# Rescheduling VectorE and GpSimd work around the last attention batch and the head of the FFN in a raw-Bass gated cross-attention block

A Trainium2 kernel in raw Bass, reviewed for correctness before it was run.

## The reference

~~~python
import numpy as np
import jax
import jax.numpy as jnp
def _softmax(x, axis=-1):
    return jax.nn.softmax(x, axis=axis)
def _gelu(x):
    return jax.nn.gelu(x, approximate=True)
def _silu(x):
    return jax.nn.silu(x)
def _sigmoid(x):
    return jax.nn.sigmoid(x)
def _layernorm(x, axis=-1, eps=1e-05):
    m = jnp.mean(x, axis=axis, keepdims=True)
    v = jnp.var(x, axis=axis, keepdims=True)
    return (x - m) / jnp.sqrt(v + eps)
def _scatter_add(tgt, idx, src, axis=0):
    return tgt.at[idx].add(src)
def _segment_sum(src, seg, n):
    return jax.ops.segment_sum(src, seg, n)
kernel_name = 'mk_flamingo_gated_d1_seqx_r4_825e32'
def setup_inputs(seed: int=0):
    np.random.seed(seed)
    _w = jnp.asarray
    def _rec_inputs():
        import jax
        import jax.numpy as jnp
        _rk = jax.random.key(seed)
        x = 7.22e-05 + 1 * jax.random.normal(jax.random.fold_in(_rk, 1), (4, 512, 512), jnp.float32)
        _lenS = 512 - jax.random.randint(jax.random.fold_in(_rk, 7), (4,), 0, max(1, 512 // 4) + 1, jnp.int32)
        _lenS2 = 512 - jax.random.randint(jax.random.fold_in(_rk, 8), (4,), 0, max(1, 512 // 4) + 1, jnp.int32)
        _ctx_1024P = jax.random.normal(jax.random.fold_in(_rk, 11), (4, 16, 256), jnp.float32)
        _ctx_1024c = jax.random.dirichlet(jax.random.fold_in(_rk, 511), 0.3 * jnp.ones((16,), jnp.float32), (4, 512))
        _ctx_1024t = jnp.einsum('bsk,bkd->bsd', _ctx_1024c, _ctx_1024P)
        _ctx_1024t = _ctx_1024t * jax.lax.rsqrt(jnp.mean(jnp.square(_ctx_1024t)) + 1e-12) * 0.953939
        ctx_1024 = 2.81802e-05 + 1.00001 * (_ctx_1024t + 0.3 * jax.random.normal(jax.random.fold_in(_rk, 611), (4, 512, 256), jnp.float32))
        _g = jax.random.normal(jax.random.fold_in(_rk, 9001), (2, 1), jnp.float32)
        _g = jnp.sign(_g) * jnp.maximum(jnp.abs(_g), 1.0) + (_g == 0) * 1.0
        g_xattn = _g[0]
        g_ffn = _g[1]
        return (x, ctx_1024, g_xattn, g_ffn)
    x, ctx_1024, g_xattn, g_ffn = _rec_inputs()
    def _L0_xattn_setup():
        import jax, jax.numpy as jnp
        import numpy as np
        key = jax.random.key(seed)
        ks = jax.random.split(key, 6)
        B, L, N, C, D = (8, 128, 512, 256, 128)
        return {'teacher_logits': jax.random.normal(ks[0], (B, L, N), dtype=jnp.float32), 'teacher_features': jax.random.normal(ks[1], (B, N, C), dtype=jnp.float32), 'Wq': jax.random.normal(ks[2], (D, C), dtype=jnp.float32) * (1.0 / np.sqrt(C)), 'bq': jnp.zeros((D,), dtype=jnp.float32), 'Wk': jax.random.normal(ks[3], (D, C), dtype=jnp.float32) * (1.0 / np.sqrt(C)), 'bk': jnp.zeros((D,), dtype=jnp.float32)}
    _L0_xattn_all = _L0_xattn_setup()
    _L0_xattn_in = {k: v for k, v in _L0_xattn_all.items() if k in ('Wq', 'bq', 'Wk', 'bk')}
    del _L0_xattn_all
    def _L0_ffn_setup():
        import jax, jax.numpy as jnp
        import numpy as np
        D_MODEL = 512
        D_EXPERT = 2048
        EPS = 1e-08
        def ternary_quant(w):
            scale = jnp.mean(jnp.abs(w)) + EPS
            q = jnp.clip(jnp.round(w / scale), -1.0, 1.0) * scale
            return w + jax.lax.stop_gradient(q - w)
        key = jax.random.key(seed)
        k_x, k_up, k_gate, k_down = jax.random.split(key, 4)
        std_in = 1.0 / np.sqrt(D_MODEL)
        std_exp = 1.0 / np.sqrt(D_EXPERT)
        return {'x': jax.random.normal(k_x, (4, 512, D_MODEL), dtype=jnp.float32), 'W_up': jax.random.normal(k_up, (D_EXPERT, D_MODEL), dtype=jnp.float32) * std_in, 'W_gate': jax.random.normal(k_gate, (D_EXPERT, D_MODEL), dtype=jnp.float32) * std_in, 'W_down': jax.random.normal(k_down, (D_MODEL, D_EXPERT), dtype=jnp.float32) * std_exp}
    _L0_ffn_all = _L0_ffn_setup()
    _L0_ffn_in = {k: v for k, v in _L0_ffn_all.items() if k in ('W_up', 'W_gate', 'W_down')}
    del _L0_ffn_all
    return {'x': x, 'ctx_1024': ctx_1024, 'g_xattn': g_xattn, 'g_ffn': g_ffn, 'L0_xattn_Wq': _L0_xattn_in['Wq'], 'L0_xattn_bq': _L0_xattn_in['bq'], 'L0_xattn_Wk': _L0_xattn_in['Wk'], 'L0_xattn_bk': _L0_xattn_in['bk'], 'L0_ffn_W_up': _L0_ffn_in['W_up'], 'L0_ffn_W_gate': _L0_ffn_in['W_gate'], 'L0_ffn_W_down': _L0_ffn_in['W_down']}
def reference(x, ctx_1024, g_xattn, g_ffn, L0_xattn_Wq, L0_xattn_bq, L0_xattn_Wk, L0_xattn_bk, L0_ffn_W_up, L0_ffn_W_gate, L0_ffn_W_down):
    import jax
    import jax.numpy as jnp
    def _L0_xattn_ref(teacher_logits, teacher_features, Wq, bq, Wk, bk):
        import jax, jax.numpy as jnp
        import numpy as np
        query = jnp.einsum('bnc,dc->bnd', teacher_features, Wq) + bq
        key = jnp.einsum('bnc,dc->bnd', teacher_features, Wk) + bk
        energy = jnp.einsum('bnd,bmd->bnm', query, key)
        attention = jax.nn.softmax(energy, axis=-1)
        x_m = jnp.einsum('bln,bmn->blm', teacher_logits, attention)
        return x_m
    def _L0_ffn_ref(x, W_up, W_gate, W_down):
        import jax, jax.numpy as jnp
        import numpy as np
        D_MODEL = 512
        D_EXPERT = 2048
        EPS = 1e-08
        def ternary_quant(w):
            scale = jnp.mean(jnp.abs(w)) + EPS
            q = jnp.clip(jnp.round(w / scale), -1.0, 1.0) * scale
            return w + jax.lax.stop_gradient(q - w)
        wu = ternary_quant(W_up)
        wg = ternary_quant(W_gate)
        wd = ternary_quant(W_down)
        up = jnp.einsum('bsd,ed->bse', x, wu)
        gate = jnp.einsum('bsd,ed->bse', x, wg)
        hidden = jax.nn.silu(up) * gate
        return jnp.einsum('bse,de->bsd', hidden, wd)
    x = x + jnp.tanh(g_xattn[0]) * _L0_xattn_ref(_layernorm(x, axis=-1), ctx_1024, L0_xattn_Wq, L0_xattn_bq, L0_xattn_Wk, L0_xattn_bk)
    x = x + jnp.tanh(g_ffn[0]) * _L0_ffn_ref(_layernorm(x, axis=-1), L0_ffn_W_up, L0_ffn_W_gate, L0_ffn_W_down)
    return x
_drawn_inputs = setup_inputs
def setup_inputs(seed=0):
    import zlib
    import numpy as np
    out = dict(_drawn_inputs(seed))
    spreads = {'L0_xattn_bq': (0.0, 0.1), 'L0_xattn_bk': (0.0, 0.1)}
    factors = {}
    for name, (base, spread) in spreads.items():
        noise = np.random.default_rng([zlib.crc32(name.encode()), seed]).standard_normal(out[name].shape)
        drawn = base * np.exp(spread * noise) if base else spread * noise
        out[name] = jnp.asarray(drawn.astype(out[name].dtype))
    for name, factor in factors.items():
        out[name] = (out[name] * factor).astype(out[name].dtype)
    return out
~~~

## The kernel before

This version passed the check below.

~~~python
from contextlib import ExitStack
import concourse.bass as bass
from concourse import mybir
def gated_block_kernel(nc, x, xT, ctxT, wqkT, bqk, gates, wugT, wdT, out):
    F32, F16, BF16 = mybir.dt.float32, mybir.dt.float16, mybir.dt.bfloat16
    ALU, ACT, AX = mybir.AluOpType, mybir.ActivationFunctionType, mybir.AxisListType
    ds = bass.ds
    P = 128
    NB, ROWS, DM = x.shape
    NC = ctxT.shape[2]
    KD = DM // P
    NT = ROWS // P
    NE = wdT.shape[1]
    WCOLS = NE * KD * P
    NABS = 4
    ACOLS = WCOLS // NABS
    TCH = WCOLS // (2 * NT)
    LN_EPS, Q_EPS = 1e-5, 1e-8
    XS = 2.0 ** 10
    HS = 2.0 ** -3
    assert (NB, NT, KD, NE) == (4, 4, 4, 16) and DM * XS * XS < 65504.0 ** 2 and DM * DM * HS < 65504.0
    stack = ExitStack()
    with stack:
        def sb(name, shape, dt=F32):
            return stack.enter_context(nc.sbuf_tensor(name, shape, dt))
        def sem(name):
            return stack.enter_context(nc.semaphore(name))
        x_sb = sb("x_sb", [P, NB * NT * DM])
        xt_sb = sb("xt_sb", [P, NT, KD, P])
        xh = sb("xh", [P, NB * KD * ROWS], F16)
        xl = sb("xl", [P, NB * KD * ROWS], F16)
        w_st = sb("w_st", [P, 2 * WCOLS])
        t_ug = sb("t_ug", [P, 2 * WCOLS], BF16)
        NCTX, NQK, NAT = NC * ROWS, ROWS, KD * ROWS
        shared = sb("shared", [P, NCTX + 2 * NQK + 2 * NAT + 2 * DM])
        o = 0
        ctx_sb = shared[:, o:o + NCTX]; o += NCTX
        q_sb = shared[:, o:o + NQK]; o += NQK
        k_sb = shared[:, o:o + NQK]; o += NQK
        AT0 = o; o += 2 * NAT
        p_sb = [shared[:, o + j * DM:o + (j + 1) * DM] for j in range(2)]
        t_d = shared[:, 0:WCOLS // 2].bitcast(BF16)
        o = AT0 + NAT
        a_sb = [shared[:, o + j * ROWS:o + (j + 1) * ROWS] for j in range(2)]; o += 2 * ROWS
        h_sb = [shared[:, o + j * ROWS:o + (j + 1) * ROWS] for j in range(2)]; o += 2 * ROWS
        hh = [shared[:, o + j * ROWS // 2:o + (j + 1) * ROWS // 2].bitcast(F16) for j in range(2)]; o += ROWS
        hl = [shared[:, o + j * ROWS // 2:o + (j + 1) * ROWS // 2].bitcast(F16) for j in range(2)]; o += ROWS
        x2n = [sb(f"x2n{j}", [P, DM]) for j in range(2)]
        below = sb("below", [P, TCH], BF16)
        wqk = sb("wqk", [P, NC, 2, P])
        bqk_sb = sb("bqk_sb", [P, 2])
        gate_sb = sb("gate_sb", [P, 2])
        tanh_sb = sb("tanh_sb", [P, 2])
        warm = sb("warm", [P, 2])
        ident = sb("ident", [P, P])
        mhalf = sb("mhalf", [P, 1])
        mone = sb("mone", [P, 1])
        nmax = sb("nmax", [P, NT])
        zsum = sb("zsum", [P, NT])
        rz = sb("rz", [P, NT])
        st1, mv1 = sb("st1", [P, NT, 6]), sb("mv1", [P, NT, 2])
        st2, mv2 = sb("st2", [P, NT, 6]), sb("mv2", [P, NT, 2])
        ve1, r1, tr1, km1 = (sb(n, [P, NT]) for n in ("ve1", "r1", "tr1", "km1"))
        ve2, r2 = sb("ve2", [P, NT]), sb("r2", [P, NT])
        wabs_all = sb("wabs", [P, 3 * 2 * NT])
        wabs = wabs_all[:, :].rearrange("p (m c) -> p m c", m=3)
        wabs_gate = wabs[:, 1, :]
        wred = sb("wred", [P, 3, 8])
        scale = sb("scale", [P, 3])
        thr = sb("thr", [P, 3])
        nthr = sb("nthr", [P, 3])
        su = sb("su", [P, 1])
        kap0, kap = sb("kap0", [P, 1]), sb("kap", [P, 1])
        c0, c1, c_out = sb("c0", [P, 1]), sb("c1", [P, 1]), sb("c_out", [P, 1])
        bank = [stack.enter_context(nc.psum_tensor(f"bank{j}", [P, 512], F32)) for j in range(8)]
        ps_q, ps_k = bank[0], bank[1]
        ps_e = bank[2:4]
        ps_x = bank[4:6]
        ps_pt, ps_x2t = bank[6], bank[7]
        ps_up, ps_gate = [bank[0], bank[2]], [bank[1], bank[3]]
        ps_o = bank[4:8]
        d_qk, d_gate, d_ctx, d_x, d_out = (sem(n) for n in ("d_qk", "d_gate", "d_ctx", "d_x", "d_out"))
        d_xt = [sem(f"d_xt{i}") for i in range(NT)]
        d_w = [[sem(f"d_w{m}{c}") for c in range(NABS)] for m in range(3)]
        s_id, s_const, s_tanh, s_abs, s_red, s_thr, s_coef = (
            sem(n) for n in ("s_id", "s_const", "s_tanh", "s_abs", "s_red", "s_thr", "s_coef"))
        s_proj, s_e, s_pt, s_xm, s_x2t = (sem(n) for n in ("s_proj", "s_e", "s_pt", "s_xm", "s_x2t"))
        s_qk, s_exp, s_at, s_y, s_xh = (sem(n) for n in ("s_qk", "s_exp", "s_at", "s_y", "s_xh"))
        s_max, s_rz, s_pn, s_bs, s_ln1, s_x1, s_ln2, s_x2n, s_xl = (
            sem(n) for n in ("s_max", "s_rz", "s_pn", "s_bs", "s_ln1", "s_x1", "s_ln2", "s_x2n", "s_xl"))
        s_below, s_below_d, s_tug, s_td = (sem(n) for n in ("s_below", "s_below_d", "s_tug", "s_td"))
        s_pool, s_r1, s_r2 = sem("s_pool"), sem("s_r1"), sem("s_r2")
        s_up, s_gt, s_dn, s_bank = (sem(n) for n in ("s_up", "s_gt", "s_dn", "s_bank"))
        s_a, s_hh, s_h, s_hl, s_out = (sem(n) for n in ("s_a", "s_hh", "s_h", "s_hl", "s_out"))
        def x_tile(b, i):
            return x_sb[:, ds(b * (NT * DM) + i * DM, DM)]
        def at_batch(b):
            return shared[:, ds((b % 2) * NAT + AT0, NAT)].rearrange("p (k m) -> p k m", k=KD)
        def ln_batch(t, b):
            return t[:, ds(b * (KD * ROWS), KD * ROWS)].rearrange("p (k t) -> p k t", k=KD)
        def begins(b, i):
            return isinstance(b, int) and b == 0 and i >= 2
        def e_bank(b, i):
            return (ps_x if begins(b, i) else ps_e)[i % 2][:, :]
        def p_rows(b, i):
            return shared[:, AT0 + NAT + (i % 2) * DM:AT0 + NAT + (i % 2 + 1) * DM] if begins(b, i) else p_sb[i % 2]
        def hold(eng, s, value):
            eng.wait_ge(s, value)
            eng.nop(nofuse=True)
        block = stack.enter_context(nc.Block())
        @block.sync
        def _(sp):
            sp.dma_start(wqk[:, :, :, :], wqkT).then_inc(d_qk, 16)
            sp.dma_start(bqk_sb[:, :], bqk).then_inc(d_qk, 16)
            def load_ctx(b):
                sp.dma_start(ctx_sb, ctxT[ds(b, 1)].rearrange("b p c r -> p (b c r)")).then_inc(d_ctx, 16)
            def load_xt(b, i):
                sp.dma_start(xt_sb[:, i, :, :],
                             xT[ds(b, 1), i].rearrange("b p k t -> p (b k) t")).then_inc(d_xt[i], 16)
            load_ctx(0)
            sp.dma_start(gate_sb[:, :], gates).then_inc(d_gate, 16)
            for i in range(NT):
                load_xt(0, i)
            for c in range(NABS):
                if c == 1:
                    sp.wait_ge(s_proj, 2)
                    load_ctx(1)
                sp.dma_start(w_st[:, c * ACOLS:(c + 1) * ACOLS],
                             wugT[0][:, c * ACOLS:(c + 1) * ACOLS]).then_inc(d_w[0][c], 16)
            for c in range(NABS):
                sp.dma_start(w_st[:, WCOLS + c * ACOLS:WCOLS + (c + 1) * ACOLS],
                             wugT[1][:, c * ACOLS:(c + 1) * ACOLS]).then_inc(d_w[1][c], 16)
            with sp.Fori(0, NB - 2) as b:
                sp.wait_ge(s_proj, b * 2 + 4)
                load_ctx(b + 2)
                for i in range(NT):
                    sp.wait_ge(s_xm, b * NT + i + 1)
                    load_xt(b + 1, i)
            def load_down(c):
                sp.wait_ge(s_tug, 2 * c + 2)
                sp.dma_start(w_st[:, c * ACOLS:(c + 1) * ACOLS],
                             wdT.rearrange("p e n -> p (e n)")[:, c * ACOLS:(c + 1) * ACOLS]).then_inc(d_w[2][c], 16)
            load_down(0)
            load_down(1)
            for i in range(NT):
                sp.wait_ge(s_xm, (NB - 2) * NT + i + 1)
                load_xt(NB - 1, i)
                if i == 2:
                    load_down(2)
            load_down(3)
            with sp.Fori(0, NB) as b:
                for j in range(NT):
                    sp.wait_ge(s_out, b * NT + j + 1)
                    sp.dma_start(out[ds(b, 1), j * P:(j + 1) * P, :].rearrange("b p n -> p (b n)"),
                                 x_tile(b, j)).then_inc(d_out, 16)
            sp.wait_ge(d_out, 16 * NB * NT)
        @block.gpsimd
        def _(pool):
            def load_x(b):
                if b > 0:
                    pool.wait_ge(d_x, 16 * b)
                pool.dma_start(x_sb[:, b * NT * DM:(b + 1) * NT * DM].rearrange("p (i n) -> p i n", i=NT),
                               x[b].rearrange("(i p) n -> p i n", p=P)).then_inc(d_x, 16)
            pool.memset(ident[:, :], 0.0).then_inc(s_id, 1)
            pool.memset(mhalf[:, :], -0.5).then_inc(s_const, 1)
            pool.memset(mone[:, :], -1.0).then_inc(s_const, 1)
            pool.wait_ge(s_id, 1)
            pool.affine_select(out=ident[:, :], in_=ident[:, :], compare_op=ALU.not_equal, fill=1.0, base=0,
                               pattern=[[-1, P]], channel_multiplier=1).then_inc(s_id, 1)
            pool.wait_ge(d_qk, 32)
            load_x(0)
            reds = [0]
            def red(ins):
                reds[0] += 1
                ins.then_inc(s_red, 1)
                pool.wait_ge(s_red, reds[0])
            def weight_scale(m):
                pool.wait_ge(s_abs, (NABS, NABS + 2 * NT, 2 * NABS + 2 * NT)[m])
                if m == 1:
                    red(pool.tensor_tensor(wred[:, m, 0:4], wabs[:, m, 0:4], wabs[:, m, 4:8], ALU.add))
                four = wred[:, m, 0:4] if m == 1 else wabs[:, m, 0:4]
                red(pool.tensor_tensor(wred[:, m, 4:6], four[:, 0:2], four[:, 2:4], ALU.add))
                red(pool.tensor_tensor(wred[:, m, 6:7], wred[:, m, 4:5], wred[:, m, 5:6], ALU.add))
                red(pool.partition_all_reduce(wred[:, m, 7:8], wred[:, m, 6:7], P, bass.bass_isa.ReduceOp.add))
                red(pool.tensor_scalar(scale[:, m:m + 1], wred[:, m, 7:8], 1.0 / (P * WCOLS), Q_EPS, ALU.mult, ALU.add))
                red(pool.tensor_scalar(thr[:, m:m + 1], scale[:, m:m + 1], 0.5, 0.0, ALU.mult, ALU.add))
                pool.tensor_scalar(nthr[:, m:m + 1], scale[:, m:m + 1], -0.5, 0.0, ALU.mult, ALU.add).then_inc(s_thr, 1)
            def rstd1(b, i):
                n = 3 * i if isinstance(b, int) and b == 0 and i < 2 else (b * NT + i) * 5 - 2
                hold(pool, s_ln1, b * NT + i + 1)
                pool.tensor_scalar(ve1[:, i:i + 1], mv1[:, i, 1:2], LN_EPS, 1.0, ALU.add, ALU.mult).then_inc(s_pool, 1)
                hold(pool, s_pool, n + 1)
                pool.tensor_tensor(r1[:, i:i + 1], ve1[:, i:i + 1], mhalf[:, :], ALU.pow).then_inc(s_pool, 1)
                hold(pool, s_pool, n + 2)
                pool.tensor_tensor(tr1[:, i:i + 1], r1[:, i:i + 1], tanh_sb[:, 0:1], ALU.mult).then_inc(s_pool, 1)
                hold(pool, s_pool, n + 3)
                pool.tensor_scalar(km1[:, i:i + 1], mv1[:, i, 0:1], tr1[:, i:i + 1], -1.0, ALU.mult, ALU.mult)\
                    .then_inc(s_r1, 1)
            def rstd2(b, i, final=False):
                n = (b * NT + i) * 5 + 6 - (3 if final else 0)
                hold(pool, s_ln2, b * NT + i + 1)
                pool.tensor_scalar(ve2[:, i:i + 1], mv2[:, i, 1:2], LN_EPS, XS ** -2, ALU.add, ALU.mult)\
                    .then_inc(s_pool, 1)
                hold(pool, s_pool, n + 1)
                pool.tensor_tensor(r2[:, i:i + 1], ve2[:, i:i + 1], mhalf[:, :], ALU.pow).then_inc(s_pool, 1)
                hold(pool, s_pool, n + 2)
                pool.nop().then_inc(s_r2, 1)
            pool.wait_ge(s_tanh, 1)
            pool.wait_ge(s_const, 2)
            rstd1(0, 0)
            rstd1(0, 1)
            load_x(1)
            def attention(b, first=False, last=False):
                for i in range(NT):
                    rstd2(b, i, final=last and i == NT - 1)
                    if i + 2 < NT:
                        rstd1(b, i + 2)
                    elif not last:
                        rstd1(b + 1, i + 2 - NT)
                    if first and i == 1:
                        load_x(2)
                    if last and i == 0:
                        weight_scale(1)
                if first:
                    load_x(3)
                    weight_scale(0)
                    red(pool.tensor_scalar(kap0[:, :], scale[:, 0:1], XS / HS, 0.0, ALU.mult, ALU.add))
                    red(pool.tensor_tensor(kap[:, :], kap0[:, :], mone[:, :], ALU.pow))
                    pool.tensor_scalar(su[:, :], scale[:, 0:1], 1.0 / XS, 0.0, ALU.mult, ALU.add).then_inc(s_coef, 1)
                if last:
                    weight_scale(2)
            attention(0, first=True)
            with pool.Fori(1, NB - 1) as b:
                attention(b)
            attention(NB - 1, last=True)
            red(pool.tensor_tensor(c0[:, :], scale[:, 0:1], scale[:, 1:2], ALU.mult))
            red(pool.tensor_scalar(c1[:, :], scale[:, 2:3], c0[:, :], 1.0 / HS, ALU.mult, ALU.mult))
            pool.tensor_tensor(c_out[:, :], c1[:, :], tanh_sb[:, 1:2], ALU.mult).then_inc(s_coef, 1)
        @block.tensor
        def _(pe):
            def project(b, m):
                if m == 0:
                    pe.wait_ge(d_ctx, (b + 1) * 16)
                for c in range(NC):
                    last = pe.matmul((ps_q, ps_k)[m][:, :], wqk[:, c, m, :], ctx_sb[:, c * ROWS:(c + 1) * ROWS],
                                     start=(c == 0), stop=(c == NC - 1))
                last.then_inc(s_proj, 1)
            def energy(b, i):
                if i == 0:
                    pe.wait_ge(s_qk, b * 2 + 2)
                if i >= 2 and not begins(b, i):
                    pe.wait_ge(s_exp, b * NT + i - 1)
                pe.matmul(e_bank(b, i), q_sb[:, i * P:(i + 1) * P], k_sb, start=True, stop=True).then_inc(s_e, 1)
            def transpose_p(b, i):
                pe.wait_ge(s_pn, b * NT + i + 1)
                pe.wait_ge(s_at, b * NT + i)
                for k in range(KD):
                    last = pe.transpose(ps_pt[:, k * P:(k + 1) * P], p_rows(b, i)[:, k * P:(k + 1) * P], ident[:, :])
                last.then_inc(s_pt, 1)
            def mix(b, i):
                if i == 0:
                    pe.wait_ge(s_at, b * NT + NT)
                pe.wait_ge(d_xt[i], (b + 1) * 16)
                if not (isinstance(b, int) and b * NT + i < 2):
                    pe.wait_ge(s_x1, b * NT + i - 1)
                at = at_batch(b)
                for k in range(KD):
                    last = pe.matmul(ps_x[i % 2][:, :], xt_sb[:, i, k, :], at[:, k, :],
                                     start=(k == 0), stop=(k == KD - 1))
                last.then_inc(s_xm, 1)
            def transpose_x(g, i):
                pe.wait_ge(s_x2n, g + 1)
                pe.wait_ge(s_xl, g)
                for k in range(KD):
                    last = pe.transpose(ps_x2t[:, k * P:(k + 1) * P], x2n[i % 2][:, k * P:(k + 1) * P], ident[:, :])
                last.then_inc(s_x2t, 1)
            pe.wait_ge(d_qk, 32)
            pe.wait_ge(s_id, 2)
            project(0, 0)
            project(0, 1)
            for i in range(NT):
                energy(0, i)
            for i in range(NT - 1):
                if i == NT - 2:
                    project(1, 0)
                transpose_p(0, i)
            def attention(b, first=False, last=False):
                if not (first or last):
                    project(b + 1, 0)
                if not (first or last):
                    transpose_x(b * NT - 2, NT - 2)
                transpose_p(b, NT - 1)
                if not last:
                    project(b + 1, 1)
                for i in range(NT):
                    if not last and i == NT - 1:
                        transpose_p(b + 1, NT - 2)
                    mix(b, i)
                    if last:
                        transpose_x(b * NT + i - 2, (i - 2) % NT)
                    if not last:
                        if i == 0:
                            energy(b + 1, 0)
                            energy(b + 1, 1)
                        elif i < NT - 1:
                            transpose_p(b + 1, i - 1)
                        if i in (1, 2):
                            energy(b + 1, i + 1)
                    if not last and not (first and i == 0) and i < NT - 1:
                        transpose_x(b * NT + i - 1, i - 1)
            attention(0, first=True)
            with pe.Fori(1, NB - 1) as b:
                attention(b)
            attention(NB - 1, last=True)
            def up_gate(b, e, par, free=True, head=False, between=None):
                if free:
                    pe.wait_ge(s_h, b * NE + e - 1)
                hi, lo = ln_batch(xh, b), ln_batch(xl, b)
                for m, (ps, done) in enumerate(((ps_up, s_up), (ps_gate, s_gt))):
                    if head and m == 1:
                        pe.wait_ge(s_tug, e + (WCOLS // TCH + 1))
                    for k in range(KD):
                        w = t_ug[:, ds(e * (KD * P) + (m * WCOLS + k * P), P)]
                        pe.matmul(ps[par][:, :], w, hi[:, k, :], start=(k == 0), stop=False)
                        last = pe.matmul(ps[par][:, :], w, lo[:, k, :], start=False, stop=(k == KD - 1))
                    last.then_inc(done, 1)
                    if m == 0 and between:
                        between()
            def down(b, e, par, first=False, last=False, head=False):
                if head:
                    pe.wait_ge(s_td, e + 1)
                pe.wait_ge(s_hl, b * NE + e + 1)
                w = t_d[:, ds(e * DM, DM)]
                for j in range(NT):
                    if first and not head:
                        pe.wait_ge(s_out, b * NT + j - (NT - 1))
                    pe.matmul(ps_o[j][:, :], hh[par][:, j * P:(j + 1) * P], w, start=first, stop=False)
                    ins = pe.matmul(ps_o[j][:, :], hl[par][:, j * P:(j + 1) * P], w, start=False, stop=last)
                    if last:
                        ins.then_inc(s_bank, 1)
                    elif j == NT - 1:
                        ins.then_inc(s_dn, 1)
            def ffn(b, head=False, tail=False):
                up_gate(b, 1, 1, free=not head, head=head,
                        between=(lambda: transpose_x(NB * NT - 1, NT - 1)) if head else None)
                down(b, 0, 0, first=True, head=head)
                with pe.Fori(1, NE // 2) as r:
                    up_gate(b, r * 2, 0, head=head)
                    down(b, r * 2 - 1, 1, head=head)
                    up_gate(b, r * 2 + 1, 1, head=head)
                    down(b, r * 2, 0, head=head)
                if not tail:
                    up_gate(b + 1, 0, 0)
                down(b, NE - 1, 1, last=True, head=head)
            up_gate(0, 0, 0, free=False, head=True)
            transpose_x(NB * NT - 2, NT - 2)
            ffn(0, head=True)
            with pe.Fori(1, NB - 1) as b:
                ffn(b)
            ffn(NB - 1, tail=True)
        @block.scalar
        def _(act):
            def sum_abs(m, c):
                act.wait_ge(d_w[m][c], 16)
                cols = slice(c * ACOLS, (c + 1) * ACOLS)
                junk = (t_d if m == 2 else t_ug)[:, cols]
                act.activation(junk, w_st[:, cols], ACT.Abs, accum_out=wabs[:, m, c:c + 1]).then_inc(s_abs, 1)
            def sum_abs_gate(chunk):
                cols = ds(chunk * TCH + WCOLS, TCH)
                act.activation(t_ug[:, cols], w_st[:, cols], ACT.Abs,
                               accum_out=wabs_gate[:, ds(chunk, 1)]).then_inc(s_abs, 1)
            def bias_qk(b, m):
                if m == 0 and not (isinstance(b, int) and b == 0):
                    act.wait_ge(s_e, b * NT)
                act.wait_ge(s_proj, b * 2 + m + 1)
                act.activation((q_sb, k_sb)[m], (ps_q, ps_k)[m][:, :], ACT.Identity,
                               bias=bqk_sb[:, m:m + 1]).then_inc(s_qk, 1)
            def exp_row(b, i):
                if not (isinstance(b, int) and b == 0):
                    act.wait_ge(s_pt, b * NT + i - 1)
                act.wait_ge(s_max, b * NT + i + 1)
                act.activation(p_rows(b, i), e_bank(b, i), ACT.Exp, bias=nmax[:, i:i + 1],
                               accum_out=zsum[:, i:i + 1]).then_inc(s_exp, 1)
            def norm_p(b, i):
                act.wait_ge(s_rz, b * NT + i + 1)
                act.activation(p_rows(b, i), p_rows(b, i), ACT.Copy, scale=rz[:, i:i + 1]).then_inc(s_pn, 1)
            def copy_at(b, i):
                act.wait_ge(s_pt, b * NT + i + 1)
                act.activation(at_batch(b)[:, :, i * P:(i + 1) * P],
                               ps_pt[:, :].rearrange("p (k m) -> p k m", k=KD), ACT.Copy).then_inc(s_at, 1)
            def shift_x(b, i):
                act.wait_ge(s_r1, b * NT + i + 1)
                act.activation(x_tile(b, i), x_tile(b, i), ACT.Identity, bias=km1[:, i:i + 1]).then_inc(s_y, 1)
            def high_x(b, i, g):
                act.wait_ge(s_x2t, g + 1)
                act.activation(ln_batch(xh, b)[:, :, i * P:(i + 1) * P],
                               ps_x2t[:, :].rearrange("p (k t) -> p k t", k=KD), ACT.Copy).then_inc(s_xh, 1)
            act.wait_ge(d_gate, 16)
            act.activation(tanh_sb[:, :], gate_sb[:, :], ACT.Tanh).then_inc(s_tanh, 1)
            act.wait_ge(d_qk, 32)
            bias_qk(0, 0)
            bias_qk(0, 1)
            for i in range(NT):
                exp_row(0, i)
                if i > 0:
                    norm_p(0, i - 1)
            copy_at(0, 0)
            norm_p(0, NT - 1)
            for i in range(1, NT - 1):
                copy_at(0, i)
            def attention(b, first=False, last=False):
                if not last:
                    bias_qk(b + 1, 0)
                if not (first or last):
                    high_x(b - 1, NT - 2, b * NT - 2)
                copy_at(b, NT - 1)
                shift_x(b, 0)
                if last:
                    act.activation(warm[:, :], tanh_sb[:, :], ACT.Silu)
                else:
                    bias_qk(b + 1, 1)
                if first:
                    sum_abs(0, 0)
                    sum_abs(0, 1)
                elif not last:
                    sum_abs_gate(b * NT - NT)
                    sum_abs_gate(b * NT + (1 - NT))
                for i in range(NT):
                    if not last and i == NT - 1:
                        copy_at(b + 1, NT - 2)
                        norm_p(b + 1, NT - 1)
                    if last:
                        high_x(b if i > 1 else b - 1, (i - 2) % NT, b * NT + i - 2)
                    elif i == 0:
                        exp_row(b + 1, 0)
                        exp_row(b + 1, 1)
                        if not first:
                            high_x(b - 1, NT - 1, b * NT - 1)
                        norm_p(b + 1, 0)
                        norm_p(b + 1, 1)
                    elif i < NT - 1:
                        copy_at(b + 1, i - 1)
                        exp_row(b + 1, i + 1)
                        high_x(b, i - 1, b * NT + i - 1)
                        if i == 1:
                            norm_p(b + 1, 2)
                    if i < NT - 1:
                        shift_x(b, i + 1)
                    if first and i in (0, 3):
                        sum_abs(0, 2 + (i > 0))
                    elif first:
                        pass
                    elif last:
                        sum_abs(2, i)
                    elif i < 2:
                        sum_abs_gate(b * NT + (i + 2 - NT))
            attention(0, first=True)
            for c in range(NABS):
                act.wait_ge(d_w[1][c], 16)
            with act.Fori(1, NB - 1) as b:
                attention(b)
            attention(NB - 1, last=True)
            high_x(NB - 1, NT - 2, NB * NT - 2)
            def silu(b, e, par, head=False):
                act.wait_ge(s_up, b * NE + e + 1)
                if not head:
                    act.wait_ge(s_h, b * NE + e - 1)
                act.activation(a_sb[par], ps_up[par][:, :], ACT.Silu, scale=su[:, :]).then_inc(s_a, 1)
            def high_h(b, e, par, head=False):
                act.wait_ge(s_h, b * NE + e + 1)
                if isinstance(e, int) and e == 1 and not head:
                    act.wait_ge(s_bank, b * NT)
                elif isinstance(e, int) and e == 0 and not head:
                    act.wait_ge(s_dn, b * (NE - 1))
                elif not isinstance(e, int):
                    act.wait_ge(s_dn, b * (NE - 1) + e - 1)
                act.activation(hh[par], h_sb[par], ACT.Copy).then_inc(s_hh, 1)
            def ffn(b, head=False):
                for e in range(2):
                    silu(b, e, e, head)
                    if head and e == 0:
                        high_x(NB - 1, NT - 1, NB * NT - 1)
                    high_h(b, e, e, head)
                with act.Fori(1, NE // 2) as r:
                    for e in range(2):
                        silu(b, r * 2 + e, e)
                        high_h(b, r * 2 + e, e)
            act.wait_ge(s_coef, 1)
            ffn(0, head=True)
            with act.Fori(1, NB) as b:
                ffn(b)
        @block.vector
        def _(dve):
            def row_max(b, i):
                dve.wait_ge(s_e, b * NT + i + 1)
                dve.tensor_reduce(nmax[:, i:i + 1], e_bank(b, i), AX.X, ALU.max, negate=True).then_inc(s_max, 1)
            def row_rsum(b, i):
                hold(dve, s_exp, b * NT + i + 1)
                dve.reciprocal(rz[:, i:i + 1], zsum[:, i:i + 1]).then_inc(s_rz, 1)
            def stats1(b, i):
                if i == 0:
                    hold(dve, d_x, (b + 1) * 16)
                dve.bn_stats(st1[:, i, :], x_tile(b, i)).then_inc(s_bs, 1)
            def aggregate1(b, i):
                early = isinstance(b, int) and b == 0 and i < 2
                hold(dve, s_bs, i + 1 if early else (b * NT + i) * 2)
                dve.bn_aggr(mv1[:, i, :], st1[:, i, :]).then_inc(s_ln1, 1)
            def make_x1(b, i):
                dve.wait_ge(s_y, b * NT + i + 1)
                hold(dve, s_xm, b * NT + i + 1)
                dve.scalar_tensor_tensor(x_tile(b, i), ps_x[i % 2][:, :], tr1[:, i:i + 1], x_tile(b, i),
                                         ALU.mult, ALU.add).then_inc(s_x1, 1)
            def stats2(b, i):
                hold(dve, s_x1, b * NT + i + 1)
                dve.bn_stats(st2[:, i, :], x_tile(b, i)).then_inc(s_bs, 1)
            def aggregate2(b, i, n):
                hold(dve, s_bs, n)
                dve.bn_aggr(mv2[:, i, :], st2[:, i, :]).then_inc(s_ln2, 1)
            def norm_x1(b, i):
                if not (isinstance(b, int) and b * NT + i < 2):
                    dve.wait_ge(s_x2t, b * NT + i - 1)
                hold(dve, s_r2, b * NT + i + 1)
                dve.tensor_scalar(x2n[i % 2][:, :], x_tile(b, i), mv2[:, i, 0:1], r2[:, i:i + 1],
                                  ALU.subtract, ALU.mult).then_inc(s_x2n, 1)
            def low_x(b, i, g):
                hold(dve, s_xh, g + 1)
                cols = slice(i * P, (i + 1) * P)
                dve.tensor_tensor(ln_batch(xl, b)[:, :, cols], ps_x2t[:, :].rearrange("p (k t) -> p k t", k=KD),
                                  ln_batch(xh, b)[:, :, cols], ALU.subtract).then_inc(s_xl, 1)
            def is_below(at, n, m, tmp, done):
                dve.tensor_scalar(tmp, w_st[:, ds(at, n)], nthr[:, m:m + 1], None, ALU.is_lt).then_inc(done, 1)
            def is_above_less(dst, at, n, m, tmp, done):
                dve.scalar_tensor_tensor(dst, w_st[:, ds(at, n)], thr[:, m:m + 1], tmp,
                                         ALU.is_gt, ALU.subtract).then_inc(done, 1)
            def up_below(chunk):
                is_below(chunk * TCH, TCH, 0, below[:, :], s_below)
            def up_ternary(chunk):
                hold(dve, s_below, chunk + 1)
                is_above_less(t_ug[:, ds(chunk * TCH, TCH)], chunk * TCH, TCH, 0, below[:, :], s_tug)
            def ternary_gate(e):
                hold(dve, s_tug, e + WCOLS // TCH)
                is_below(e * DM + WCOLS, DM, 1, below[:, 0:DM], s_below)
                hold(dve, s_below, e + WCOLS // TCH + 1)
                is_above_less(t_ug[:, ds(e * DM + WCOLS, DM)], e * DM + WCOLS, DM, 1, below[:, 0:DM], s_tug)
            def ternary_down(e):
                is_below(e * DM, DM, 2, below[:, DM:2 * DM], s_below_d)
                hold(dve, s_below_d, e + 1)
                is_above_less(t_d[:, ds(e * DM, DM)], e * DM, DM, 2, below[:, DM:2 * DM], s_td)
            row_max(0, 0)
            for i in range(NT):
                if i + 1 < NT:
                    row_max(0, i + 1)
                row_rsum(0, i)
            for i in range(2):
                stats1(0, i)
                aggregate1(0, i)
            def attention(b, first=False, last=False):
                for i in range(NT):
                    nb, ni = (b, i + 2) if i + 2 < NT else (b + 1, i + 2 - NT)
                    more = not (last and i + 2 >= NT)
                    if i == 0 and not (first or last):
                        low_x(b - 1, NT - 2, b * NT - 2)
                    make_x1(b, i)
                    if not last and i == 0:
                        row_max(b + 1, 0)
                    if not last and i < NT - 1:
                        row_max(b + 1, i + 1)
                    stats2(b, i)
                    if more:
                        stats1(nb, ni)
                    aggregate2(b, i, NB * NT * 2 if last and i == NT - 1 else (b * NT + i) * 2 + 3)
                    if more:
                        aggregate1(nb, ni)
                    if not last and i == 0:
                        row_rsum(b + 1, 0)
                    if not last and i < NT - 1:
                        row_rsum(b + 1, i + 1)
                    if last:
                        low_x(b if i > 1 else b - 1, (i - 2) % NT, b * NT + i - 2)
                    if not last and 0 < i < NT - 1:
                        low_x(b, i - 1, b * NT + i - 1)
                    if i == 0 and not (first or last):
                        low_x(b - 1, NT - 1, b * NT - 1)
                    if not (first or last):
                        up_below(b * NT + (i - NT))
                    norm_x1(b, i)
                    if not (first or last):
                        up_ternary(b * NT + (i - NT))
                    if last and i in (1, 2):
                        if i == 1:
                            dve.wait_ge(s_thr, 2)
                        ternary_gate(i - 1)
            attention(0, first=True)
            dve.wait_ge(s_thr, 1)
            with dve.Fori(1, NB - 1) as b:
                attention(b)
            attention(NB - 1, last=True)
            low_x(NB - 1, NT - 2, NB * NT - 2)
            def make_h(b, e, par, head=False):
                if not head:
                    dve.wait_ge(s_hh, b * NE + e - 1)
                dve.wait_ge(s_gt, b * NE + e + 1)
                hold(dve, s_a, b * NE + e + 1)
                dve.scalar_tensor_tensor(h_sb[par], a_sb[par], kap[:, :], ps_gate[par][:, :],
                                         ALU.mult, ALU.mult).then_inc(s_h, 1)
            def low_h(b, e, par):
                hold(dve, s_hh, b * NE + e + 1)
                dve.tensor_tensor(hl[par], h_sb[par], hh[par], ALU.subtract).then_inc(s_hl, 1)
            def ffn(b, head=False):
                def pair(e0, end=False):
                    for j in range(2):
                        e = e0 + j
                        make_h(b, e, j, head and isinstance(e0, int) and e0 == 0)
                        if head and isinstance(e, int) and e == 0:
                            low_x(NB - 1, NT - 1, NB * NT - 1)
                        low_h(b, e, j)
                        if head and not (end and j == 1):
                            ternary_down(e + 1)
                        if head and not end:
                            ternary_gate(e + 2)
                pair(0)
                with dve.Fori(1, NE // 2 - 1) as r:
                    pair(r * 2)
                pair(NE - 2, end=True)
                for j in range(NT):
                    hold(dve, s_bank, b * NT + j + 1)
                    if head and j == 0:
                        dve.wait_ge(s_coef, 2)
                    dve.scalar_tensor_tensor(x_tile(b, j), ps_o[j][:, :], c_out[:, :], x_tile(b, j),
                                             ALU.mult, ALU.add).then_inc(s_out, 1)
            dve.wait_ge(s_thr, 3)
            ternary_down(0)
            ffn(0, head=True)
            with dve.Fori(1, NB) as b:
                ffn(b)
def kernel(x, ctx_1024, g_xattn, g_ffn, L0_xattn_Wq, L0_xattn_bq, L0_xattn_Wk, L0_xattn_bk,
           L0_ffn_W_up, L0_ffn_W_gate, L0_ffn_W_down):
    import numpy as np
    import concourse.bacc as bacc
    from concourse.bass_utils import run_bass_kernel_spmd
    P = 128
    f = np.ascontiguousarray
    x, ctx = np.asarray(x), np.asarray(ctx_1024)
    NB, T, D = x.shape
    C = ctx.shape[2]
    E = L0_ffn_W_up.shape[0]
    def in_chunks(w):
        return np.asarray(w).reshape(E // P, P, D // P, P).transpose(3, 0, 2, 1).reshape(P, -1)
    wqk = np.stack([np.asarray(L0_xattn_Wq).T, np.asarray(L0_xattn_Wk).T], 1)
    arrays = {
        "x": f(x),
        "xT": f(x.reshape(NB, T // P, P, D // P, P).transpose(0, 1, 4, 3, 2)),
        "ctxT": f(ctx.reshape(NB, T, C // P, P).transpose(0, 3, 2, 1)),
        "wqkT": f(wqk.reshape(C // P, P, 2, P).transpose(1, 0, 2, 3)),
        "bqk": f(np.stack([np.asarray(L0_xattn_bq), np.asarray(L0_xattn_bk)], 1)),
        "gates": f(np.broadcast_to(np.stack([np.asarray(g_xattn)[0], np.asarray(g_ffn)[0]])[None, :], (P, 2))),
        "wugT": f(np.stack([in_chunks(L0_ffn_W_up), in_chunks(L0_ffn_W_gate)])),
        "wdT": f(np.asarray(L0_ffn_W_down).T.reshape(E // P, P, D).transpose(1, 0, 2)),
    }
    nc = bacc.Bacc("TRN2", target_bir_lowering=False, num_devices=1)
    aps = [nc.dram_tensor(f"in_{n}", a.shape, mybir.dt.from_np(a.dtype), kind="ExternalInput").ap()
           for n, a in arrays.items()]
    out = nc.dram_tensor("out", (NB, T, D), mybir.dt.float32, kind="ExternalOutput").ap()
    gated_block_kernel(nc, *aps, out)
    r = run_bass_kernel_spmd(nc, [{f"in_{n}": a for n, a in arrays.items()}], core_ids=[0])
    return r.results[0]["out"]
~~~

## The change

The change shortens the critical path where attention hands over to the FFN. GpSimd computes the gate-weight scale at the start of the last attention batch. VectorE fills its waits there with the `low_x` residuals and the gate ternarisation, placed ahead of `norm_x1`. At the head of the FFN, the first `make_h` no longer waits behind `ternary_down(0)`, and `low_h(0,0)` is issued before the last `low_x` so that TensorE can start the first down projection sooner.

~~~diff
--- before.py
+++ after.py
@@ -210,18 +210,18 @@
             rstd1(0, 0)
             rstd1(0, 1)
             load_x(1)
             def attention(b, first=False, last=False):
+                if last:
+                    weight_scale(1)
                 for i in range(NT):
                     rstd2(b, i, final=last and i == NT - 1)
                     if i + 2 < NT:
                         rstd1(b, i + 2)
                     elif not last:
                         rstd1(b + 1, i + 2 - NT)
                     if first and i == 1:
                         load_x(2)
-                    if last and i == 0:
-                        weight_scale(1)
                 if first:
                     load_x(3)
                     weight_scale(0)
                     red(pool.tensor_scalar(kap0[:, :], scale[:, 0:1], XS / HS, 0.0, ALU.mult, ALU.add))
@@ -565,32 +565,36 @@
                         row_max(b + 1, 0)
                     if not last and i < NT - 1:
                         row_max(b + 1, i + 1)
                     stats2(b, i)
-                    if more:
+                    if last and i < 2:
+                        low_x(b - 1, i + NT - 2, b * NT + i - 2)
+                    elif more:
                         stats1(nb, ni)
                     aggregate2(b, i, NB * NT * 2 if last and i == NT - 1 else (b * NT + i) * 2 + 3)
+                    if last and i < 2:
+                        stats1(nb, ni)
                     if more:
                         aggregate1(nb, ni)
                     if not last and i == 0:
                         row_rsum(b + 1, 0)
                     if not last and i < NT - 1:
                         row_rsum(b + 1, i + 1)
-                    if last:
-                        low_x(b if i > 1 else b - 1, (i - 2) % NT, b * NT + i - 2)
+                    if last and i > 1:
+                        low_x(b, i - 2, b * NT + i - 2)
                     if not last and 0 < i < NT - 1:
                         low_x(b, i - 1, b * NT + i - 1)
                     if i == 0 and not (first or last):
                         low_x(b - 1, NT - 1, b * NT - 1)
                     if not (first or last):
                         up_below(b * NT + (i - NT))
+                    if last and i == 1:
+                        dve.wait_ge(s_thr, 2)
+                    if last and i in (1, 3):
+                        ternary_gate(i // 2)
                     norm_x1(b, i)
                     if not (first or last):
                         up_ternary(b * NT + (i - NT))
-                    if last and i in (1, 2):
-                        if i == 1:
-                            dve.wait_ge(s_thr, 2)
-                        ternary_gate(i - 1)
             attention(0, first=True)
             dve.wait_ge(s_thr, 1)
             with dve.Fori(1, NB - 1) as b:
                 attention(b)
@@ -611,10 +615,13 @@
                     for j in range(2):
                         e = e0 + j
                         make_h(b, e, j, head and isinstance(e0, int) and e0 == 0)
                         if head and isinstance(e, int) and e == 0:
+                            dve.wait_ge(s_thr, 3)
+                            ternary_down(0)
+                        low_h(b, e, j)
+                        if head and isinstance(e, int) and e == 0:
                             low_x(NB - 1, NT - 1, NB * NT - 1)
-                        low_h(b, e, j)
                         if head and not (end and j == 1):
                             ternary_down(e + 1)
                         if head and not end:
                             ternary_gate(e + 2)
@@ -627,10 +634,8 @@
                     if head and j == 0:
                         dve.wait_ge(s_coef, 2)
                     dve.scalar_tensor_tensor(x_tile(b, j), ps_o[j][:, :], c_out[:, :], x_tile(b, j),
                                              ALU.mult, ALU.add).then_inc(s_out, 1)
-            dve.wait_ge(s_thr, 3)
-            ternary_down(0)
             ffn(0, head=True)
             with dve.Fori(1, NB) as b:
                 ffn(b)
 def kernel(x, ctx_1024, g_xattn, g_ffn, L0_xattn_Wq, L0_xattn_bq, L0_xattn_Wk, L0_xattn_bk,
~~~

## The check

The check is the build for the chip, then a run in the instruction-level simulator with its race detector on. The run must end, and the outputs must be finite and agree with the reference within bounds. The ways it can end:

A. it passes
B. a data race: two accesses to the same memory (SBUF, PSUM or DRAM) that nothing orders, a PSUM bank conflict among them
C. a semaphore race: a wait that different increments can meet, or an increment or clear that is not ordered with a wait and can change what the wait sees
D. deadlock or hang: instructions wait on each other for ever, whether the build finds the cycle, the simulator stops, or the run times out
E. NaN or inf turns up in an output or on the way
F. wrong values: finite, but they differ from the reference by more than the check allows
G. a read of memory that was never written or still holds another tile's data, or an access out of bounds
H. the build refuses the kernel: no space, an operand or instruction that the hardware rules do not allow, or a check of the builder such as low-precision accumulation
I. the chip stops the program with an error

## The review, before the run

**`s_bs` counts.** Before the last batch 26 statistics have run.
- At i=0, `stats2` makes 27, `aggregate2` waits for 27, the moved `stats1` makes 28 and `aggregate1` waits for 28.
- At i=1 the same steps give 29, 29, 30, 30.
- At i=2 the count and wait are 31, and at i=3 they are 32. Safe.

**GpSimd `weight_scale(1)` moved first.**
- It waits `s_abs >= 12`, which is 4 up sums plus 8 gate chunks. ScalarE issues the last of these in batch 2 at i=1, and nothing before it needs GpSimd's batch 3. No cycle.
- The `reds` order is unchanged, and the `s_pool` bases (76 and 78 at the end) still match.

**`low_x` in the last batch.** The g values 10, 11, 12, 13 keep their order, then 14. Each needs `s_xh >= g+1` from `high_x`, which needs `transpose_x(g)`, which needs `s_xl >= g` and `s_x2n >= g+1`. All are met by earlier work, so there is no deadlock.

**`ternary_gate`.** Gate 0 (i=1) waits `s_thr >= 2` and `s_tug >= 8`. Gate 1 moves to i=3 and brings `s_tug` to 10. TensorE needs 9 and 10 in `up_gate(0,0)` and `up_gate(0,1)`. Both arrive without depending on those matmuls.

**`ternary_down(0)` after `make_h(0,0)`.** `s_thr >= 3` follows from `s_abs >= 16`, which ScalarE reaches before `silu`. TensorE needs `s_td >= 1` only in `down(0,0)`. No cycle.

**`low_h(0,0)` before `low_x(3,3,15)`.** `low_h` needs `high_h(0,0)`, which stands behind `high_x(15)` on ScalarE, which needs `transpose_x(15)`, which needs `s_xl >= 15`. That count is already there, so it does not hang. The PSUM aliasing is the trouble.
- `ps_x2t = bank[7]`, and `ps_o = bank[4:8]`, so `ps_o[3]` is the same bank.
- `low_x(NB - 1, NT - 1, ...)` reads all 512 columns of `ps_x2t` on VectorE.
- `down(0, 0, 0, first=True, head=True)` writes `ps_o[3][:, :]` with `start=first` on TensorE.
- TensorE waits only for `s_td >= 1` and `s_hl >= 1`. The line `if first and not head: pe.wait_ge(s_out, ...)` is skipped at the head, and nothing after `transpose_x(15)` waits for `s_xl >= 16`.
- In the old order `low_x(15)` stood before `low_h(0,0)` on VectorE, so `s_hl >= 1` implied that bank 7 had been read.
- In the new order `ternary_down(0)` and `low_h(0,0)` both precede `low_x(15)`. Both of TensorE's waits can be met while that read is pending or running.

No other chain closes this. `s_xh >= 16` orders only ScalarE's read of the bank. The matmuls for j=0..2 come first and probably leave about a microsecond, so the values may well come out right. That is timing, not ordering. The Trainium skill's PSUM page says that a TensorE write and a VectorE access on one bank and quadrant must be guarded by a semaphore, because the hardware does not arbitrate.

**Second weak spot: `below[:, DM:2*DM]`.** `ternary_down(1)` rewrites it after `ternary_down(0)` reads it, with only `low_h` and `low_x` between. Previously `s_h`, then `s_hh`, ordered the two. Now only VectorE program order does, and that is probably enough for a write after a read.

**Shapes, dtypes, numerics.** Every moved call keeps its arguments, and nothing new is read unwritten.

The place that deserves the least trust is the swap of `low_h` and `low_x(15)`, against `down(0,0)` writing bank 7.

Chances: A 6%, B 87%, C 2%, D 2%, E 0.5%, F 1%, G 0.5%, H 0.5%, I 0.5%.

Forecast: B

## The result

The version failed with a data race.

~~~text
RaceCondition: Single-core race (core 0)
WRITE(below) without proper synchronization with prior op READ(below) which is DVE instruction #166, but this WRITE is only synchronized with DVE instructions through #165.
Prior Instruction I-2714 : DVE TensorScalarPtr out=[dt.bfloat16@shared_set:[[14336, 128], [1, 512]]] in=[dt.float32@w_st_set:[[16384, 128], [1, 512]], dt.float32@thr_set+2:[[3, 128], [1, 1]], dt.bfloat16@below_set+512:[[1024, 128], [1, 512]]] op0=AluOpType.is_gt reverse0=False op1=AluOpType.subtract reverse1=False apply_transpose=False is_tensor_scalar_addr=False is_scalar_tensor_tensor=True is_tensor_tensor_scan=False negate_second_output=False  update:S[s_td]++1
Current Instruction I-2721 : DVE TensorScalarPtr out=[dt.bfloat16@below_set+512:[[1024, 128], [1, 512]]] in=[dt.float32@w_st_set+512:[[16384, 128], [1, 512]], dt.float32@nthr_set+2:[[3, 128], [1, 1]]] op0=AluOpType.is_lt reverse0=False op1=AluOpType.bypass reverse1=False apply_transpose=False is_tensor_scalar_addr=False is_scalar_tensor_tensor=False is_tensor_tensor_scan=False negate_second_output=False  update:S[s_below_d]++1
~~~

## The repair

A later version passed the same check. Against the failing version:

~~~diff
--- before.py
+++ after.py
@@ -334,6 +334,8 @@
                 for j in range(NT):
                     if first and not head:
                         pe.wait_ge(s_out, b * NT + j - (NT - 1))
+                    if first and head and j == NT - 1:
+                        pe.wait_ge(s_xl, NB * NT)
                     pe.matmul(ps_o[j][:, :], hh[par][:, j * P:(j + 1) * P], w, start=first, stop=False)
                     ins = pe.matmul(ps_o[j][:, :], hl[par][:, j * P:(j + 1) * P], w, start=False, stop=last)
                     if last:
@@ -543,6 +545,8 @@
                 hold(dve, s_below, e + WCOLS // TCH + 1)
                 is_above_less(t_ug[:, ds(e * DM + WCOLS, DM)], e * DM + WCOLS, DM, 1, below[:, 0:DM], s_tug)
             def ternary_down(e):
+                if isinstance(e, int) and e == 1:
+                    hold(dve, s_td, 1)
                 is_below(e * DM, DM, 2, below[:, DM:2 * DM], s_below_d)
                 hold(dve, s_below_d, e + 1)
                 is_above_less(t_d[:, ds(e * DM, DM)], e * DM, DM, 2, below[:, DM:2 * DM], s_td)
~~~

## Which parts matter

Each of these was run through the same check:

- only the part of the repair at lines 337 to 337 (from `pe.matmul(ps_o[j][:, :], hh[par][:, j * P:(j + 1) * P], w, start=first`) of the failing version: failed with a data race, as before
- only the part of the repair at lines 546 to 546 (from `is_below(e * DM, DM, 2, below[:, DM:2 * DM], s_below_d)`) of the failing version: failed with a data race ("PsumBankConflict: PSUM bank conflict (core 0): PE WRITE(bank7) and the earlier DVE READ(bank7) both use PSUM bank 7, partitions 0-31, and nothing orders them: the earlier instruction is DVE instruction #168 and engine PE is only synchronized with DVE instructions through #167. Two engines may not access one 2048-byte PSUM bank within the same 32-partition quadrant at the same time, reads included and whether or not their bytes overlap (here partitions 0-127 on DVE and 0-127 on PE): the bank is one single-ported RAM per partition and the hardware does not")

## Why

The reordering opened two separate races. The runs of the repair's parts show that each one fails the check alone.

**The reported race: `below[:, DM:2 * DM]`.** Every `ternary_down(e)` uses the same half of `below` as scratch: `is_below` writes it, then `is_above_less` reads it. The prior instruction reads `below_set+512`, writes `shared_set` from its start (`t_d`) and updates `s_td`, so it is the second half of `ternary_down(0)`. The current one reads `w_st_set+512`, writes `below_set+512` and updates `s_below_d`, so it is the first half of `ternary_down(1)`.

VectorE's data instructions can be counted over all trips, without the nops:

- prelude 12;
- first batch 34;
- two middle batches of 44;
- last batch 28;
- `low_x` 14: 1.

That is 163. Then follow `make_h(0,0)` as #164, `ternary_down(0)` as #165 and #166, `low_h(0,0)` as #167, `low_x` 15 as #168, and the rewrite in `ternary_down(1)` as #169.

Of the waits VectorE has passed by #169, these are the ones that bear on the count:

- `hold(dve, s_below_d, e + 1)` inside `ternary_down(0)` proves #165.
- The `s_hh` wait in `low_h` goes through ScalarE's `high_h` and `s_h` to `make_h`, and proves only #164.
- The `s_xh` wait in `low_x` proves nothing later.

Hence "only synchronized with DVE instructions through #165", one short of the reader.

In the old order `ternary_down(0)` stood before `make_h(0,0)`. The `s_h`–`s_hh` round trip therefore proved a later VectorE instruction complete, and the reader with it. For later `e` the chain still holds, because `make_h(e)` comes after `ternary_down(e)`. Only `e == 1` lost it.

**The hidden race: bank 7.** `ps_x2t` is `bank[7]` and is also `ps_o[3]`. `low_x` 15 (#168) reads it. At the head, `down(0, 0, …)` writes `ps_o[3]` after waiting only for `s_td` (#166) and `s_hl` (#167). Swapping `low_h` ahead of `low_x` removed the implied order. The run with only the `below` part repaired reports exactly this: the read is #168 and PE is synchronized through #167.

**The repair.** `hold(dve, s_td, 1)` before the rewrite waits for #166 itself. `pe.wait_ge(s_xl, NB * NT)` at `j == NT - 1` waits for the sixteenth `low_x`, the last reader of bank 7 before the FFN output. Both are real orderings on the right completion, so they are cures and do not merely silence the check. `low_x` 15 needs nothing from `down(0, 0)`, so the new PE wait cannot deadlock.

Both parts are needed. The PE wait alone fails as before, and the hold alone meets the bank conflict.

**Not involved.** The passing version keeps the earlier `weight_scale(1)`, the moved `stats1` and `low_x` calls and the moved `ternary_gate` calls.

**Not settled.** No run shows whether output values were ever wrong. The first message does not mention bank 7; that this second race was already present there follows from the code and the part run.

## On a chip

The bank 7 race could do harm: the Trainium skill's page "PSUM — Partial Sum Buffer" says that a TensorE write overlapping a VectorE read of one bank and quadrant raises a collision error and mostly gives the reader wrong data. The six matmuls into the other three banks come first, so the overlap may rarely happen, and no chip run is shown. For the `below` rewrite nothing shown proves harm: it is a write after a read on one in-order engine with two other VectorE instructions between, while the hazard measured in the skill is a read after a write.

## The review in hindsight

The forecast of B was right. The step that decided it was noticing that `ps_x2t` and `ps_o[3]` are both bank 7, then checking which VectorE instruction each of TensorE's waits proves. The run with only the `below` part repaired confirms that finding in the same terms.

The race reported first was the review's second weak spot. It described the lost chain correctly: "Previously `s_h`, then `s_hh`, ordered the two." It then let the place go with "that is probably enough for a write after a read." That assumed VectorE program order counts as ordering for this check.

The kernel itself points the other way. `ternary_gate` opens with `hold(dve, s_tug, e + WCOLS // TCH)` before it rewrites `below[:, 0:DM]`, which is a wait for VectorE's own earlier reader. Listing what each wait proves, as was done for TensorE, would have stopped one instruction before the reader.

## What to carry to other kernels

When instructions are reordered within one engine, list for each moved instruction the orderings that its old place gave for free, and recheck every reuse of scratch and of aliased PSUM banks against the last instruction that a wait now proves complete. The detector used here does not accept program order on VectorE as protection for rewriting a buffer that the same engine has just read. A semaphore raised by an instruction that now stands before the one in question proves nothing about the latter, even if the raising instruction used to stand later in the stream. One report can hide another, so go on looking after the first race is explained.
